# Reordering of the tensor engine's turn: split triangular and Gram products, and a later K product and residual add in the turn with K and B but no A

A Trainium2 kernel in raw Bass, reviewed for correctness before it was run.

## The reference

~~~python
import numpy as np
import jax
import jax.numpy as jnp
def _softmax(x, axis=-1):
    return jax.nn.softmax(x, axis=axis)
def _gelu(x):
    return jax.nn.gelu(x, approximate=True)
def _silu(x):
    return jax.nn.silu(x)
def _sigmoid(x):
    return jax.nn.sigmoid(x)
def _layernorm(x, axis=-1, eps=1e-05):
    m = jnp.mean(x, axis=axis, keepdims=True)
    v = jnp.var(x, axis=axis, keepdims=True)
    return (x - m) / jnp.sqrt(v + eps)
def _scatter_add(tgt, idx, src, axis=0):
    return tgt.at[idx].add(src)
def _segment_sum(src, seg, n):
    return jax.ops.segment_sum(src, seg, n)
kernel_name = 'mk_adj_preln_d2_adj_r2_3ed6f8'
def setup_inputs(seed: int=0):
    np.random.seed(seed)
    _w = jnp.asarray
    def _rec_inputs():
        import jax
        import jax.numpy as jnp
        _gk = jax.random.key(seed)
        x = -0.0003929 + 0.9999 * jax.random.normal(jax.random.fold_in(_gk, 1), (32, 256, 512), jnp.float32)
        _a = jax.random.bernoulli(jax.random.fold_in(_gk, 2), 0.0078125, (256, 256))
        _a = jnp.logical_or(_a, jnp.swapaxes(_a, -1, -2))
        _a = jnp.logical_or(_a, jnp.eye(256, dtype=bool))
        _af = _a.astype(jnp.float32)
        _af = _af * jax.random.uniform(jax.random.fold_in(_gk, 3), (256, 256), jnp.float32, 0.05, 0.198159)
        adj = _af
        return (x, adj)
    x, adj = _rec_inputs()
    def _L0_gnn_setup():
        import jax, jax.numpy as jnp
        import numpy as np
        NEG_SLOPE = 0.01
        key = jax.random.key(seed)
        k1, k2, k3, k4, k5 = jax.random.split(key, 5)
        B, C, N, O = (32, 256, 512, 256)
        x = jax.random.normal(k1, (B, C, N), dtype=jnp.float32)
        wq = jax.random.normal(k2, (C,), dtype=jnp.float32) * (1.0 / np.sqrt(C))
        wk = jax.random.normal(k3, (C,), dtype=jnp.float32) * (1.0 / np.sqrt(C))
        wm = jax.random.normal(k4, (O, C), dtype=jnp.float32) * (1.0 / np.sqrt(C))
        bm = jax.random.normal(k5, (O,), dtype=jnp.float32) * 0.01
        return {'x': x, 'wq': wq, 'wk': wk, 'wm': wm, 'bm': bm}
    _L0_gnn_all = _L0_gnn_setup()
    _L0_gnn_in = {k: v for k, v in _L0_gnn_all.items() if k in ('wq', 'wk', 'bm')}
    del _L0_gnn_all
    def _L1_gnn_setup():
        import jax, jax.numpy as jnp
        import numpy as np
        EPS = 1e-08
        def _row_stochastic_causal(A, causal_mask):
            A = A * causal_mask
            deg = jnp.maximum(A.sum(axis=-1, keepdims=True), EPS)
            return A / deg
        key = jax.random.key(seed)
        k = jax.random.split(key, 5)
        B, N, D = (4, 1024, 512)
        s = 1.0 / np.sqrt(D)
        h = jax.random.normal(k[0], (B, N, D), dtype=jnp.float32)
        W_lang = jax.random.normal(k[1], (D, D), dtype=jnp.float32) * s
        W_grav = jax.random.normal(k[2], (D, D), dtype=jnp.float32) * s
        W_V = jax.random.normal(k[3], (D, D), dtype=jnp.float32) * s
        W_O = jax.random.normal(k[4], (D, D), dtype=jnp.float32) * s
        causal_mask = jnp.tril(jnp.ones((N, N), dtype=jnp.float32))
        gate_logit = jnp.zeros((), jnp.float32)
        log_sigma = jnp.zeros((), jnp.float32)
        return {'h': h, 'causal_mask': causal_mask, 'W_lang': W_lang, 'W_grav': W_grav, 'W_V': W_V, 'W_O': W_O, 'gate_logit': gate_logit, 'log_sigma': log_sigma}
    _L1_gnn_all = _L1_gnn_setup()
    _L1_gnn_in = {k: v for k, v in _L1_gnn_all.items() if k in ('W_lang', 'W_grav', 'W_V', 'W_O', 'gate_logit', 'log_sigma')}
    del _L1_gnn_all
    return {'x': x, 'adj': adj, 'L0_gnn_wq': _L0_gnn_in['wq'], 'L0_gnn_wk': _L0_gnn_in['wk'], 'L0_gnn_bm': _L0_gnn_in['bm'], 'L1_gnn_W_lang': _L1_gnn_in['W_lang'], 'L1_gnn_W_grav': _L1_gnn_in['W_grav'], 'L1_gnn_W_V': _L1_gnn_in['W_V'], 'L1_gnn_W_O': _L1_gnn_in['W_O'], 'L1_gnn_gate_logit': _L1_gnn_in['gate_logit'], 'L1_gnn_log_sigma': _L1_gnn_in['log_sigma']}
def reference(x, adj, L0_gnn_wq, L0_gnn_wk, L0_gnn_bm, L1_gnn_W_lang, L1_gnn_W_grav, L1_gnn_W_V, L1_gnn_W_O, L1_gnn_gate_logit, L1_gnn_log_sigma):
    import jax
    import jax.numpy as jnp
    def _L0_gnn_ref(x, wq, wk, wm, bm):
        import jax, jax.numpy as jnp
        import numpy as np
        NEG_SLOPE = 0.01
        q = jnp.einsum('c,bcn->bn', wq, x)
        k = jnp.einsum('c,bcn->bn', wk, x)
        scores = q[:, None, :] + k[:, :, None]
        scores = jnp.where(scores > 0, scores, NEG_SLOPE * scores)
        att = jax.nn.softmax(scores, axis=-1)
        agg = jnp.einsum('bcn,bmn->bcm', x, att)
        out = jnp.einsum('oc,bcm->bom', wm, agg) + bm[None, :, None]
        return jax.nn.relu(out)
    def _L1_gnn_ref(h, causal_mask, W_lang, W_grav, W_V, W_O, gate_logit, log_sigma):
        import jax, jax.numpy as jnp
        import numpy as np
        EPS = 1e-08
        def _row_stochastic_causal(A, causal_mask):
            A = A * causal_mask
            deg = jnp.maximum(A.sum(axis=-1, keepdims=True), EPS)
            return A / deg
        z_l = jnp.einsum('bnd,ed->bne', h, W_lang)
        z_g = jnp.einsum('bnd,ed->bne', h, W_grav)
        v = jnp.einsum('bnd,ed->bne', h, W_V)
        N = h.shape[-2]
        not_eye = 1.0 - jnp.eye(N, dtype=h.dtype)
        zn = z_l / jnp.maximum(jnp.linalg.norm(z_l, axis=-1, keepdims=True), EPS)
        A_l = jnp.maximum(jnp.einsum('bnd,bmd->bnm', zn, zn), 0.0) * not_eye
        sq = jnp.sum(z_g * z_g, axis=-1, keepdims=True)
        d2 = jnp.maximum(sq + jnp.swapaxes(sq, -1, -2) - 2.0 * jnp.einsum('bnd,bmd->bnm', z_g, z_g), 0.0)
        sigma = jnp.exp(log_sigma)
        A_g = jnp.exp(-d2 / (2.0 * sigma * sigma)) * not_eye
        K_l = _row_stochastic_causal(A_l, causal_mask)
        K_g = _row_stochastic_causal(A_g, causal_mask)
        w_l = jax.nn.sigmoid(gate_logit)
        K = w_l * K_l + (1.0 - w_l) * K_g
        out = jnp.einsum('bnm,bmd->bnd', K, v)
        return jnp.einsum('bnd,ed->bne', out, W_O)
    h = jnp.maximum(_layernorm(x, axis=-1), 0.0)
    x = x + _L0_gnn_ref(h, L0_gnn_wq, L0_gnn_wk, adj, L0_gnn_bm)
    h = jnp.maximum(_layernorm(x, axis=-1), 0.0)
    x = x + _L1_gnn_ref(h, adj, L1_gnn_W_lang, L1_gnn_W_grav, L1_gnn_W_V, L1_gnn_W_O, L1_gnn_gate_logit, L1_gnn_log_sigma)
    return x
_drawn_inputs = setup_inputs
def setup_inputs(seed=0):
    import zlib
    import numpy as np
    out = dict(_drawn_inputs(seed))
    spreads = {}
    factors = {'L0_gnn_wq': 8.0, 'L0_gnn_wk': 8.0, 'L0_gnn_bm': 6.229, 'L1_gnn_W_lang': 4.445}
    for name, (base, spread) in spreads.items():
        noise = np.random.default_rng([zlib.crc32(name.encode()), seed]).standard_normal(out[name].shape)
        drawn = base * np.exp(spread * noise) if base else spread * noise
        out[name] = jnp.asarray(drawn.astype(out[name].dtype))
    for name, factor in factors.items():
        out[name] = (out[name] * factor).astype(out[name].dtype)
    return out
~~~

## The kernel before

This version passed the check below.

Parts that the change does not touch are left out, as marked.

~~~python
from contextlib import ExitStack
import concourse.bass as bass
from concourse import mybir
P = 128
F32 = mybir.dt.float32
F32R = mybir.dt.float32r
ALU = mybir.AluOpType
ACT = mybir.ActivationFunctionType
AX_X = mybir.AxisListType.X
RMAX = bass.bass_isa.ReduceOp.max
SLOPE = 0.01
LN_EPS = 1e-5
EPS = 1e-8
def reached(eng, semaphore, count):
    if not (isinstance(count, int) and count <= 0):
        eng.wait_ge(semaphore, count)
def reached_apart(eng, semaphore, count, passed):
    eng.wait_ge(semaphore, count)
    if not isinstance(count, int):
        eng.sem_inc(passed, 1)
def program(nc, x, adj, wq, wk, bm, w_lang, w_grav, w_v, w_o, gate_logit, log_sigma, out):
    B, C, D = x.shape
    CT = C // P
    DT = D // P
    TRI = [max((d + 1) * P, 2 * P) for d in range(DT)]
    FOLD_ORDER = (0, 3, 1, 2)
    assert C == 2 * P and D == 4 * P and B % 2 == 0 and B >= 4
    x_v = x.rearrange("b (t p) d -> b p t d", p=P)
    out_v = out.rearrange("b (t p) d -> b p t d", p=P)
    with ExitStack() as ctx:
        def sb(name, shape, dt=F32):
            return ctx.enter_context(nc.sbuf_tensor(name, shape, dt))
        def sem(name):
            return ctx.enter_context(nc.semaphore(name))
# ... lines 35 to 50 left out
        tri_lo = sb("tri_lo", [P, 2, DT, D], F32R)
        wvo_hi = sb("wvo_hi", [P, DT, D], F32R)
        wvo_lo = sb("wvo_lo", [P, DT, D], F32R)
        xs = sb("xs", [P, 2, CT, D])
        x2 = sb("x2", [P, 2, CT, D])
# ... lines 56 to 87 left out
        rstd2 = sb("rstd2", [P, CT])
        ht_hi = sb("ht_hi", [P, DT, C], F32R)
        ht_lo = sb("ht_lo", [P, DT, C], F32R)
        t_hi = sb("t_hi", [P, 2, DT, C], F32R)
        t_lo = sb("t_lo", [P, 2, DT, C], F32R)
        y_gram = sb("y_gram", [P, 2, 2, CT, C])
        ys, gram = y_gram[:, 0], y_gram[:, 1]
# ... lines 95 to 107 left out
        bank = ctx.enter_context(nc.psum_tensor("bank", [P, 8, 512], F32))
        def as_weight(buffer):
            return buffer.rearrange("p a (t s) c -> p (a t) (s c)", s=2)
        w_slot = [[y_gram[:, part].rearrange("p k t c -> p k (t c)") for part in range(2)],
                  [lang_grav[:, :, :, :].rearrange("p a t c -> p a (t c)"), x2[:, 1]]]
        w_hi = [as_weight(t_hi[:, :, :, :]), wvo_hi]
        w_lo = [as_weight(t_lo[:, :, :, :]), wvo_lo]
        w_o_hi = [ht_hi[:, :, :].rearrange("p (t s) c -> p t (s c)", s=2), u_hi[:, :, :]]
        w_o_lo = [ht_lo[:, :, :].rearrange("p (t s) c -> p t (s c)", s=2), u_lo[:, :, :]]
        def tri_place(k, d):
            return bank[:, ((4, 4, 5, 6), (0, 0, 1, 3))[k][d], TRI[0] * (d == 1):TRI[0] * (d == 1) + TRI[d]]
# ... lines 119 to 164 left out
        r_rows_ready = sem("r_rows_ready")
        r_rows_copied = sem("r_rows_copied")
        att_made = sems("att_made", 2)
        att_hi_made = sems("att_hi_made", 2)
# ... lines 169 to 190 left out
        t_hi_made = [sems(f"t_hi_made_{k}", 2) for k in range(2)]
        t_split = [sems(f"t_split_{k}", 2) for k in range(2)]
        y_ready = sems("y_ready", 2)
        ys_copied = sems("ys_copied", 2)
        yt_ready = sems("yt_ready", 2)
# ... lines 196 to 213 left out
        k_made = sem("k_made")
        u_ready = sems("u_ready", 2)
        u_copied = sems("u_copied", 2)
        u_split = sems("u_split", 2)
# ... lines 218 to 220 left out
        agg_ready = sems("agg_ready", 2)
        out_made = sems("out_made", 2)
        def low_part(lo, full, hi, done):
            nc.vector.tensor_tensor(lo, full, hi.bitcast(F32), ALU.subtract).then_inc(done, 1)
        def product(dst, pairs, begins=True, ends=True):
            for n, ((lhs_hi, lhs_lo), (rhs_hi, rhs_lo)) in enumerate(pairs):
                nc.tensor.matmul(dst, lhs_lo, rhs_hi, start=(begins and n == 0), stop=False)
                nc.tensor.matmul(dst, lhs_hi, rhs_lo, start=False, stop=False)
                last = nc.tensor.matmul(dst, lhs_hi, rhs_hi, start=False, stop=(ends and n == len(pairs) - 1))
            return last
        def turns(eng, turn):
# ... lines 232 to 240 left out
        def which(i, half):
            if not isinstance(i, int):
                return True, True, True, True
            return tuple(0 <= i + half + ahead < B for ahead in (-1, 0, 1, 2))
        def opens(i):
            return isinstance(i, int) and i < 0
        def dma_count(i, half, ahead):
            return i * 8 + 16 * ((half + ahead) // 2 + 1)
        block = ctx.enter_context(nc.Block())
        @block.sync
        def _(sp):
# ... lines 252 to 264 left out
            def turn(i, half):
                has_k, has_b, _, has_n = which(i, half)
                if has_b and has_n:
                    for ct in range(CT):
                        sp.wait_ge(x2_made[ct], i + (half + 1))
                    sp.dma_start(xs[:, half], x_v[i + (half + 2)]).then_inc(x_loaded[half], 16)
                if has_k:
                    for ct in range(CT):
                        sp.wait_ge(out_made[ct], i + half)
                    sp.dma_start(out_v[i + (half - 1)], x2[:, 1 - half]).then_inc(stored[1 - half], 16)
            turns(sp, turn)
# ... lines 276 to 278 left out
        def _(pool):
# ... lines 280 to 309 left out
            def turn(i, half):
                _, has_b, has_a, has_n = which(i, half)
                b_count, a_count, n_count = i + (half + 1), i + (half + 2), i + (half + 3)
                if has_a:
# ... lines 314 to 318 left out
                    pool.wait_ge(r_split, a_count)
                    nc.gpsimd.tensor_tensor(r_diag[:], ident[:, None, :].to_broadcast([P, 2 * DT, P]),
                                            r_parts[:, :, None].bitcast(F32).to_broadcast([P, 2 * DT, P]),
                                            ALU.mult).then_inc(r_diag_made, 1)
                    pool.wait_ge(att_made[0], a_count)
# ... lines 324 to 340 left out
                if has_b:
# ... lines 342 to 353 left out
                    pool.wait_ge(cols_split, b_count)
                    nc.gpsimd.tensor_tensor(diag[:, 4:8, :], ident[:, None, :].to_broadcast([P, 4, P]),
                                            col_parts[:, 4:8, None].bitcast(F32).to_broadcast([P, 4, P]),
                                            ALU.mult).then_inc(row_diag_made[1], 1)
                if has_a:
# ... lines 359 to 371 left out
        def _(act):
# ... lines 373 to 416 left out
            def turn(i, half):
                has_k, has_b, has_a, has_n = which(i, half)
                k_count, b_count, a_count, n_count = i + half, i + (half + 1), i + (half + 2), i + (half + 3)
                def features_high(h):
                    act.wait_ge(ah_ready[h], a_count)
# ... lines 422 to 427 left out
                if has_b:
                    for h in (1, 0):
                        act.wait_ge(ht_ready[h], b_count)
                        nc.scalar.activation(ht_hi[:, 2 * h:2 * h + 2, :],
                                             bank[:, 4 + 3 * h, :].rearrange("p (t c) -> p t c", t=2),
                                             ACT.Relu).then_inc(ht_hi_made[h], 1)
# ... lines 434 to 441 left out
                def t_high(k, h):
                    act.wait_ge(t_ready[k][h], b_count)
                    nc.scalar.activation(t_hi[:, k, 2 * h:2 * h + 2, :],
                                         bank[:, 4 + 2 * k + h, :].rearrange("p (t c) -> p t c", t=2),
                                         ACT.Copy).then_inc(t_hi_made[k][h], 1)
                def copy_y(k):
                    act.wait_ge(y_ready[k], b_count)
                    nc.scalar.activation(ys[:, k], bank[:, 1 + k, :].rearrange("p (t c) -> p t c", t=CT),
                                         ACT.Copy).then_inc(ys_copied[k], 1)
                if has_b:
                    t_high(0, 1)
                if has_k:
                    act.wait_ge(kt_ready, k_count)
                    nc.scalar.activation(kt_hi[:], bank[:, 6, :].rearrange("p (t c) -> p t c", t=CT),
                                         ACT.Copy).then_inc(kt_hi_made, 1)
                if has_b:
                    t_high(0, 0)
                if has_a:
                    act.wait_ge(r_rows_ready, a_count)
                    nc.scalar.activation(r_rows[:], bank[:, 2, :], ACT.Copy).then_inc(r_rows_copied, 1)
                if opens(i):
                    tri_high(0)
# ... lines 464 to 496 left out
                if has_b:
# ... lines 498 to 502 left out
                    for ct in range(CT):
                        act.wait_ge(u_ready[ct], b_count)
                        nc.scalar.activation(u_hi[:, ct, :], bank[:, 1 + ct, :], ACT.Copy)
                        if has_a:
                            act.wait_ge(x2_made[ct], a_count)
                        nc.scalar.activation(msg[:, ct, :], bank[:, 1 + ct, :], ACT.Copy).then_inc(u_copied[ct], 1)
                if opens(i):
                    for n, d in enumerate(FOLD_ORDER):
                        act.wait_ge(wvo_ready, n + 1)
                        nc.scalar.activation(wvo_hi[:, d, :], bank[:, 4 + d, :], ACT.Copy).then_inc(wvo_hi_made, 1)
            turns(act, turn)
        @block.vector
        def _(dve):
# ... lines 516 to 540 left out
            def weight_low(k):
                for part in range(2):
                    rows = slice(2 * part, 2 * part + 2)
                    dve.wait_ge(w_hi_made[k], part + 1)
                    low_part(w_lo[k % 2][:, rows, :], w_slot[k % 2][part], w_hi[k % 2][:, rows, :], w_lo_made[k])
            def tri_low(k):
                dve.wait_ge(tri_hi_made[k], 1)
                for d in range(DT):
                    src = tri_place(k, d)
                    if d:
                        nc.vector.tensor_tensor(tri_lo[:, k, d, 0:d * P], src[:, 0:d * P],
                                                tri_hi[:, k, d, 0:d * P].bitcast(F32), ALU.subtract)
                    own_block = slice(d * P, (d + 1) * P)
                    last = nc.vector.scalar_tensor_tensor(out=tri_lo[:, k, d, own_block], in0=src[:, own_block],
                                                          scalar=0.5, in1=tri_hi[:, k, d, own_block].bitcast(F32),
# ... lines 556 to 558 left out
            dve.wait_ge(exp_made, 2)
            nc.vector.tensor_scalar(gate[:], gate[:], 1.0, None, ALU.add).then_inc(mix_made, 1)
            nc.vector.tensor_scalar(sigma[:], sigma[:], sigma[:, 0:1], -2.0, ALU.mult, ALU.mult).then_inc(mix_made, 1)
            dve.wait_ge(mix_made, 2)
# ... lines 563 to 571 left out
            def turn(i, half):
                has_k, has_b, has_a, has_n = which(i, half)
                k_count, b_count, a_count, n_count = i + half, i + (half + 1), i + (half + 2), i + (half + 3)
                def features_qk(h):
                    dve.wait_ge(ah_ready[1] if h else ah_hi_made[0], a_count)
                    nc.vector.tensor_copy(qk[:, 2 * h:2 * h + 2, :],
                                          bank[:, 2 * h:2 * h + 2, C:C + 2]).then_inc(qk_copied, 1)
                def features_low(h):
                    if h == 1:
                        dve.wait_ge(ah_hi_made[1], a_count)
                    low_part(ah_lo[:, 2 * h:2 * h + 2, :], bank[:, 2 * h:2 * h + 2, 0:C],
                             ah_hi[:, 2 * h:2 * h + 2, :], ah_split[h])
                if has_k:
                    dve.wait_ge(grav_made, k_count)
                    nc.vector.tensor_tensor(deg[:, 0:2], deg[:, 0:2], cols[:, 0:2], ALU.mult).then_inc(deg_scaled, 1)
                    dve.wait_ge(deg_scaled, k_count)
                    nc.vector.tensor_scalar(deg[:], deg[:], EPS, None, ALU.max).then_inc(deg_clamped, 1)
                    dve.wait_ge(deg_clamped, k_count)
                    nc.vector.tensor_tensor(coef[:, 0:2], mix[:, 0:2], cols[:, 0:2], ALU.mult)
                    nc.vector.reciprocal(deg[:], deg[:]).then_inc(deg_inverted, 1)
                def nodes_low(h):
                    dve.wait_ge(ht_hi_made[h], b_count)
                    nc.vector.scalar_tensor_tensor(
                        out=ht_lo[:, 2 * h:2 * h + 2, :],
                        in0=bank[:, 4 + 3 * h, :].rearrange("p (t c) -> p t c", t=2), scalar=0.0,
                        in1=ht_hi[:, 2 * h:2 * h + 2, :].bitcast(F32),
                        op0=ALU.max, op1=ALU.subtract).then_inc(ht_split[h], 1)
                if has_b:
                    nodes_low(1)
                if has_a:
                    features_qk(0)
                if has_k:
                    dve.wait_ge(deg_inverted, k_count)
                    nc.vector.tensor_tensor(deg[:], deg[:], coef[:], ALU.mult).then_inc(deg_mixed, 1)
                if has_b:
                    nodes_low(0)
                if has_a:
                    features_qk(1)
                    dve.wait_ge(qk_copied, a_count * 2)
                    nc.vector.reduce_max(q_part[:], qk[:, :, 0], AX_X).then_inc(q_part_made, 1)
                if has_k:
                    dve.wait_ge(deg_mixed, k_count)
                    for ct in range(CT):
                        last = nc.vector.tensor_scalar(grav[:, ct, :], grav[:, ct, :], deg[:, 2 + ct:3 + ct], None,
                                                       ALU.mult)
                    last.then_inc(grav_scaled, 1)
                if has_a:
                    dve.wait_ge(q_max_made, a_count)
                    nc.vector.tensor_scalar(q_off[:], qk[:, :, 0], q_max[:, 0:1], None, ALU.subtract)
                    nc.vector.tensor_scalar(k_pos[:], qk[:, :, 1], q_max[:, 0:1], 0.0, ALU.add,
                                            ALU.max).then_inc(qk_off_made, 1)
                if has_k:
                    dve.wait_ge(grav_scaled, k_count)
                    for ct in range(CT):
                        last = nc.vector.scalar_tensor_tensor(
                            out=lang[:, ct, :], in0=lang[:, ct, :], scalar=deg[:, ct:ct + 1], in1=grav[:, ct, :],
                            op0=ALU.mult, op1=ALU.add)
                    last.then_inc(k_made, 1)
                if has_a:
                    features_low(0)
                    features_low(1)
                if opens(i):
                    weight_low(1)
                def t_low(k, h):
                    dve.wait_ge(t_hi_made[k][h], b_count)
                    low_part(t_lo[:, k, 2 * h:2 * h + 2, :],
                             bank[:, 4 + 2 * k + h, :].rearrange("p (t c) -> p t c", t=2),
                             t_hi[:, k, 2 * h:2 * h + 2, :], t_split[k][h])
                if has_b:
                    t_low(0, 1)
                if has_k:
                    dve.wait_ge(kt_hi_made, k_count)
                    low_part(kt_lo[:], bank[:, 6, :].rearrange("p (t c) -> p t c", t=CT), kt_hi[:], kt_split)
                if has_b:
                    t_low(0, 0)
                if has_a:
                    dve.wait_ge(r_rows_copied, a_count)
                    for n in range(DT):
                        last = nc.vector.tensor_scalar(att[:, n, :], r_rows[:], att_c[:, n:n + 1], att_a[:, n:n + 1],
                                                       ALU.mult, ALU.max)
                        if n % 2:
                            last.then_inc(att_made[n // 2], 1)
                if opens(i):
                    tri_low(0)
                if has_b:
                    t_low(1, 1)
                if has_k:
                    for ct in range(CT):
                        dve.wait_ge(agg_ready[ct], k_count)
                        nc.vector.tensor_tensor(x2[:, 1 - half, ct, :], bank[:, ct, :], x2[:, 1 - half, ct, :],
                                                ALU.add).then_inc(out_made[ct], 1)
                if has_a:
                    dve.wait_ge(att_hi_made[0], a_count)
                    low_part(att_lo[:, 0:2, :], att[:, 0:2, :], att_hi[:, 0:2, :], att_split[0])
                if has_n:
                    norm_stats(half, dma_count(i, half, 2))
                if has_b:
                    t_low(1, 0)
                if has_n:
                    aggregate(stats1, mv1, stats1_made, mv1_made, n_count)
                if has_a:
                    dve.wait_ge(att_hi_made[1], a_count)
                    low_part(att_lo[:, 2, :], att[:, 2, :], att_hi[:, 2, :], att_split[1])
                    if opens(i):
                        weight_low(2)
                        tri_low(1)
                    dve.wait_ge(sum_ready, a_count)
                    nc.vector.reciprocal(inv_sum[:], bank[:, 7, :]).then_inc(inv_sum_made, 1)
                def scale_messages(ct):
                    dve.wait_ge(msg_ready[ct], a_count)
                    nc.vector.tensor_tensor(msg[:, ct, :], bank[:, 5 + ct, :], inv_sum[:],
                                            ALU.mult).then_inc(msg_scaled[ct], 1)
                if has_b:
                    for k in range(2):
                        dve.wait_ge(yt_ready[k], b_count)
                        nc.vector.tensor_tensor(gram[:, k], bank[:, 3 + k, :].rearrange("p (t c) -> p t c", t=CT),
                                                ys[:, k], ALU.add).then_inc(gram_made[k], 1)
                    for k in range(2):
                        dve.wait_ge(gram_made[k], b_count)
                        for ct in range(CT):
                            last = nc.vector.scalar_tensor_tensor(
                                out=own[:, 2 * k + ct, :], in0=gram[:, k, ct, ct * P:(ct + 1) * P], scalar=1.0, in1=ident[:],
                                op0=ALU.mult, op1=ALU.mult, accum_out=cols[:, 2 * k + ct:2 * k + ct + 1])
                    last.then_inc(sq_made, 1)
                if has_a:
                    dve.wait_ge(inv_sum_made, a_count)
                    scale_messages(0)
                if has_b:
                    dve.wait_ge(cols_hi_made, b_count)
                    nc.vector.tensor_tensor(diag[:, 0:4, :], ident[:, None, :].to_broadcast([P, 4, P]),
                                            col_parts[:, 0:4, None].bitcast(F32).to_broadcast([P, 4, P]),
                                            ALU.mult).then_inc(row_diag_made[0], 1)
                if opens(i):
                    for t in range(DT):
                        dve.wait_ge(wo_hi_made, t + 1)
                        low_part(w_o_lo[t // 2][:, t % 2, :], bank[:, t, :], w_o_hi[t // 2][:, t % 2, :], wo_split)
                if has_a:
                    scale_messages(1)
                if has_b:
                    dve.wait_ge(rows_ready, b_count)
                    rows = bank[:, 0, :].rearrange("p (k c) -> p k c", k=2)
                    nc.vector.tensor_scalar(g_bias[:], cols[:, 2:4], neg_rate[:, 0:1], None, ALU.mult)
                    nc.vector.scalar_tensor_tensor(
                        out=grav[:], in0=gram[:, 1], scalar=-2.0, in1=rows[:, 1:2, :].to_broadcast([P, CT, C]),
                        op0=ALU.mult, op1=ALU.add).then_inc(dist_made, 1)
                if has_a:
                    par = (half + 1) % 2
                    dve.wait_ge(msg_made[1], a_count)
                    reached(dve, stored[par], dma_count(i, half, -1))
                    nc.vector.tensor_tensor(x2[:, par, 1, :], xs[:, par, 1, :], msg[:, 1, :],
                                            ALU.add).then_inc(x2_made[1], 1)
                    statistics(x2[:, par], stats2, stats2_made, lambda ct: dve.wait_ge(x2_made[ct], a_count))
                    aggregate(stats2, mv2, stats2_made, mv2_made, a_count)
                if has_b:
                    nc.vector.scalar_tensor_tensor(
                        out=lang[:], in0=gram[:, 0], scalar=0.0, in1=rows[:, 0:1, :].to_broadcast([P, CT, C]),
                        op0=ALU.max, op1=ALU.mult).then_inc(relu_made, 1)
                if has_a:
                    dve.wait_ge(rstd2_made, a_count)
                    for ct in range(CT):
                        last = nc.vector.tensor_scalar(normed[:, ct, :], x2[:, par, ct, :], mv2[:, ct, 0:1],
                                                       rstd2[:, ct:ct + 1], ALU.subtract, ALU.mult)
                    last.then_inc(normed_made, 1)
                if has_b:
                    dve.wait_ge(relu_made, b_count)
                    for ct in range(CT):
                        last = nc.vector.scalar_tensor_tensor(
# ... lines 739 to 747 left out
                if opens(i):
                    for n, d in enumerate(FOLD_ORDER):
                        dve.wait_ge(wvo_hi_made, n + 1)
                        low_part(wvo_lo[:, d, :], bank[:, 4 + d, :], wvo_hi[:, d, :], wvo_split)
            turns(dve, turn)
        @block.tensor
        def _(pe):
            def turned(dst, src, done=None):
                last = nc.tensor.transpose(dst, src, ident[:])
                if done is not None:
                    last.then_inc(done, 1)
            pe.wait_ge(ident_made, 2)
            pe.wait_ge(consts_made, 2)
            pe.wait_ge(adj_loaded, 16)
            for c in range(CT):
                for o in range(CT):
                    turned(bank[:, 7, (c * CT + o) * P:(c * CT + o + 1) * P], adj_rows[:, o, c * P:(c + 1) * P],
                           adj_turned if c == o == CT - 1 else None)
            pe.wait_ge(adj_lo_made, 2)
            def triangle(k):
# ... lines 768 to 770 left out
                        pe.wait_ge(ah_split[h], 1)
                for d in range(DT):
                    last = product(tri_place(k, d),
                                   [((w_hi[k][:, t, d * P:(d + 1) * P], w_lo[k][:, t, d * P:(d + 1) * P]),
                                     (w_hi[k][:, t, 0:TRI[d]], w_lo[k][:, t, 0:TRI[d]])) for t in range(DT)])
                last.then_inc(tri_ready[k], 1)
            def turn_w_o():
                pe.wait_ge(tri_split[1], 1)
                pe.wait_ge(r_rows_copied, 1)
                pe.wait_ge(w_loaded[3], 32)
                for t in range(DT):
                    for e in range(DT):
                        turned(bank[:, t, e * P:(e + 1) * P], w_slot[1][e // 2][:, e % 2, t * P:(t + 1) * P],
                               wo_turned if e == DT - 1 else None)
            def fold_weights():
                pe.wait_ge(w_lo_made[2], 2)
                pe.wait_ge(wo_split, DT)
                pe.wait_ge(msg_scaled[0], 1)
                for n, d in enumerate(FOLD_ORDER):
                    if n == 2:
                        pe.wait_ge(msg_scaled[1], 1)
                    product(bank[:, 4 + d, :],
                            [((w_hi[0][:, t, d * P:(d + 1) * P], w_lo[0][:, t, d * P:(d + 1) * P]),
                              (w_o_hi[t // 2][:, t % 2, :], w_o_lo[t // 2][:, t % 2, :])) for t in range(DT)]).then_inc(wvo_ready, 1)
            def turn(i, half):
                has_k, has_b, has_a, _ = which(i, half)
                k_count, b_count, a_count = i + half, i + (half + 1), i + (half + 2)
                def features(h):
                    for n in range(2 * h, 2 * h + 2):
                        nodes = slice(n * P, (n + 1) * P)
                        last = product(bank[:, n, 0:C + 2],
                                       [((h1_hi[:, c, nodes], h1_lo[:, c, nodes]),
                                         (adj_t_hi[:, c, :], adj_t_lo[:, c, :])) for c in range(CT)])
                    last.then_inc(ah_ready[h], 1)
                def tri_product(k, e):
                    h, s = e // 2, e % 2
                    last = product(bank[:, 4 + 2 * k + h, s * C:(s + 1) * C],
                                   [((tri_hi[:, k, d, e * P:(e + 1) * P], tri_lo[:, k, d, e * P:(e + 1) * P]),
                                     (ht_hi[:, d, :], ht_lo[:, d, :])) for d in range(e, DT)])
                    if s == 0:
                        last.then_inc(t_ready[k][h], 1)
                def spread(dst, diagonals):
                    nc.tensor.matmul(dst, ones[:], diagonals[:, 4:8, :].rearrange("p t n -> p (t n)"),
                                     start=True, stop=False)
                    return nc.tensor.matmul(dst, ones[:], diagonals[:, 0:4, :].rearrange("p t n -> p (t n)"),
                                            start=False, stop=True)
                def y_product(k):
                    for t in range(CT):
                        nodes = slice(t * P, (t + 1) * P)
                        last = product(bank[:, 1 + k, t * C:(t + 1) * C],
                                       [((t_hi[:, k, e, nodes], t_lo[:, k, e, nodes]),
                                         (ht_hi[:, e, :], ht_lo[:, e, :])) for e in range(DT)])
                    last.then_inc(y_ready[k], 1)
                def turn_y(k):
                    pe.wait_ge(ys_copied[k], b_count)
                    for t in range(CT):
                        for s in range(CT):
                            turned(bank[:, 3 + k, (t * CT + s) * P:(t * CT + s + 1) * P],
                                   ys[:, k, s, t * P:(t + 1) * P], yt_ready[k] if t == s == CT - 1 else None)
                def messages(ct, first, last):
                    outs = slice(ct * P, (ct + 1) * P)
                    return product(bank[:, 5 + ct, :],
                                   [((ah_hi[:, n, outs], ah_lo[:, n, outs]),
                                     (att_hi[:, n, :], att_lo[:, n, :])) for n in range(first, last)],
                                   begins=first == 0, ends=last == DT)
                def mixed_nodes():
                    for t in range(CT):
                        nodes = slice(t * P, (t + 1) * P)
                        product(bank[:, 1 + t, :],
                                [((ht_hi[:, d, nodes], ht_lo[:, d, nodes]),
                                  (wvo_hi[:, d, :], wvo_lo[:, d, :])) for d in range(DT)]).then_inc(u_ready[t], 1)
                if has_a:
                    pe.wait_ge(h1_split, a_count)
                    if has_k:
                        pe.wait_ge(relu_made, k_count)
                        pe.wait_ge(u_copied[0], k_count)
                    features(0)
                if has_b:
                    pe.wait_ge(normed_made, b_count)
                    if isinstance(i, int) and i + half == 0:
                        pe.wait_ge(wvo_split, DT)
                    for h in (1, 0):
                        for s in range(2):
                            d = 2 * h + s
                            for t in range(CT):
                                turned(bank[:, 4 + 3 * h, (s * CT + t) * P:(s * CT + t + 1) * P],
                                       normed[:, t, d * P:(d + 1) * P], ht_ready[h] if s == t == 1 else None)
                if has_a:
                    if has_k:
                        pe.wait_ge(u_copied[1], k_count)
                    features(1)
                if opens(i):
                    triangle(0)
                if has_b:
                    pe.wait_ge(ht_split[1], b_count)
                    tri_product(0, 3)
                    tri_product(0, 2)
                    pe.wait_ge(ht_split[0], b_count)
                    tri_product(0, 1)
                    tri_product(0, 0)
                if has_k:
                    pe.wait_ge(k_made, k_count)
                    for t in range(CT):
                        for s in range(CT):
                            turned(bank[:, 6, (t * CT + s) * P:(t * CT + s + 1) * P],
                                   lang[:, s, t * P:(t + 1) * P], kt_ready if t == s == CT - 1 else None)
                if has_b:
                    tri_product(1, 3)
                    tri_product(1, 2)
                if has_a:
                    pe.wait_ge(r_diag_made, a_count)
                    pe.wait_ge(ah_split[1], a_count)
                    spread(bank[:, 2, :], r_diag).then_inc(r_rows_ready, 1)
                if opens(i):
                    triangle(1)
                if has_k:
                    pe.wait_ge(kt_split, k_count)
                    pe.wait_ge(u_split[1], k_count)
                    if has_a:
                        pe.wait_ge(ah_split[0], a_count)
                    for t in range(CT):
                        nodes = slice(t * P, (t + 1) * P)
                        product(bank[:, t, :],
                                [((kt_hi[:, m, nodes], kt_lo[:, m, nodes]),
                                  (u_hi[:, m, :], u_lo[:, m, :])) for m in range(CT)]).then_inc(agg_ready[t], 1)
                if has_b:
                    tri_product(1, 1)
                    tri_product(1, 0)
                    for h in range(2):
                        pe.wait_ge(t_split[0][h], b_count)
                    if has_k:
                        pe.wait_ge(out_made[1], k_count)
                    y_product(0)
                    pe.wait_ge(t_split[1][1], b_count)
                if has_a:
                    pe.wait_ge(sum_split, a_count)
                    nc.tensor.matmul(bank[:, 7, :], ones[:], sum_lo[:], start=True, stop=False)
                    nc.tensor.matmul(bank[:, 7, :], ones[:], sum_hi[:], start=False, stop=True).then_inc(sum_ready, 1)
                if has_b:
                    pe.wait_ge(t_split[1][0], b_count)
                    if has_a:
                        pe.wait_ge(r_rows_copied, a_count)
                    y_product(1)
                    turn_y(0)
                if opens(i):
                    pe.wait_ge(tri_split[0], 1)
                if has_a:
                    pe.wait_ge(att_split[0], a_count)
                    messages(0, 0, 1)
                if has_b:
                    turn_y(1)
                if has_a:
                    pe.wait_ge(att_split[1], a_count)
                    pe.wait_ge(att_tail_split, a_count)
                    messages(0, 1, DT).then_inc(msg_ready[0], 1)
                    if opens(i):
                        turn_w_o()
                    messages(1, 0, DT).then_inc(msg_ready[1], 1)
                if has_b:
                    if not has_a:
                        mixed_nodes()
                    for part in range(2):
                        pe.wait_ge(row_diag_made[part], b_count)
                    spread(bank[:, 0, :], diag).then_inc(rows_ready, 1)
                    if has_a:
                        mixed_nodes()
                if opens(i):
                    fold_weights()
            turns(pe, turn)
_INS = ["x", "adj", "L0_gnn_wq", "L0_gnn_wk", "L0_gnn_bm", "L1_gnn_W_lang", "L1_gnn_W_grav", "L1_gnn_W_V",
        "L1_gnn_W_O", "L1_gnn_gate_logit", "L1_gnn_log_sigma"]
def kernel(**inputs):
    import numpy as _np
    import concourse.bacc as _bacc
    from concourse import mybir as _mybir
    from concourse.bass_utils import run_bass_kernel_spmd as _run
    nc = _bacc.Bacc("TRN2", target_bir_lowering=False, num_devices=1)
    arrays, args = {}, []
    for name in _INS:
        a = _np.ascontiguousarray(inputs[name])
        if a.ndim == 0:
            a = a.reshape(1)
        arrays[f"in_{name}"] = a
        args.append(nc.dram_tensor(f"in_{name}", a.shape, _mybir.dt.from_np(a.dtype), kind="ExternalInput").ap())
    shape = inputs["x"].shape
    args.append(nc.dram_tensor("out_x", shape, _mybir.dt.float32, kind="ExternalOutput").ap())
    program(nc, *args)
    r = _run(nc, [arrays], core_ids=[0])
    return r.results[0]["out_x"]
~~~

## The change

The change keeps the tensor engine supplied with work while it waits for other engines. The last step of one triangular product now follows the transposes of the mixing matrix, and the second Gram product is cut so that its first part runs before the attention-sum matmuls. In the turn with a K and a B stage but no A stage left, the product with K and its residual add move behind the Gram work, to fill the wait for the diagonals. The mixed-node product then takes one place for all turns, after the row spread.

~~~diff
--- before.py
+++ after.py
@@ -654,13 +654,16 @@
                 if opens(i):
                     tri_low(0)
                 if has_b:
                     t_low(1, 1)
-                if has_k:
+                k_late = has_k and has_b and not has_a
+                def add_residual():
                     for ct in range(CT):
                         dve.wait_ge(agg_ready[ct], k_count)
                         nc.vector.tensor_tensor(x2[:, 1 - half, ct, :], bank[:, ct, :], x2[:, 1 - half, ct, :],
                                                 ALU.add).then_inc(out_made[ct], 1)
+                if has_k and not k_late:
+                    add_residual()
                 if has_a:
                     dve.wait_ge(att_hi_made[0], a_count)
                     low_part(att_lo[:, 0:2, :], att[:, 0:2, :], att_hi[:, 0:2, :], att_split[0])
                 if has_n:
@@ -700,8 +703,10 @@
                     dve.wait_ge(cols_hi_made, b_count)
                     nc.vector.tensor_tensor(diag[:, 0:4, :], ident[:, None, :].to_broadcast([P, 4, P]),
                                             col_parts[:, 0:4, None].bitcast(F32).to_broadcast([P, 4, P]),
                                             ALU.mult).then_inc(row_diag_made[0], 1)
+                if k_late:
+                    add_residual()
                 if opens(i):
                     for t in range(DT):
                         dve.wait_ge(wo_hi_made, t + 1)
                         low_part(w_o_lo[t // 2][:, t % 2, :], bank[:, t, :], w_o_hi[t // 2][:, t % 2, :], wo_split)
@@ -801,27 +806,30 @@
                         last = product(bank[:, n, 0:C + 2],
                                        [((h1_hi[:, c, nodes], h1_lo[:, c, nodes]),
                                          (adj_t_hi[:, c, :], adj_t_lo[:, c, :])) for c in range(CT)])
                     last.then_inc(ah_ready[h], 1)
-                def tri_product(k, e):
+                def tri_product(k, e, first=None, last_d=DT):
                     h, s = e // 2, e % 2
+                    first = e if first is None else first
                     last = product(bank[:, 4 + 2 * k + h, s * C:(s + 1) * C],
                                    [((tri_hi[:, k, d, e * P:(e + 1) * P], tri_lo[:, k, d, e * P:(e + 1) * P]),
-                                     (ht_hi[:, d, :], ht_lo[:, d, :])) for d in range(e, DT)])
-                    if s == 0:
+                                     (ht_hi[:, d, :], ht_lo[:, d, :])) for d in range(first, last_d)],
+                                   begins=first == e, ends=last_d == DT)
+                    if s == 0 and last_d == DT:
                         last.then_inc(t_ready[k][h], 1)
                 def spread(dst, diagonals):
                     nc.tensor.matmul(dst, ones[:], diagonals[:, 4:8, :].rearrange("p t n -> p (t n)"),
                                      start=True, stop=False)
                     return nc.tensor.matmul(dst, ones[:], diagonals[:, 0:4, :].rearrange("p t n -> p (t n)"),
                                             start=False, stop=True)
-                def y_product(k):
-                    for t in range(CT):
-                        nodes = slice(t * P, (t + 1) * P)
-                        last = product(bank[:, 1 + k, t * C:(t + 1) * C],
-                                       [((t_hi[:, k, e, nodes], t_lo[:, k, e, nodes]),
-                                         (ht_hi[:, e, :], ht_lo[:, e, :])) for e in range(DT)])
-                    last.then_inc(y_ready[k], 1)
+                def y_product(k, t, first, last_e):
+                    nodes = slice(t * P, (t + 1) * P)
+                    last = product(bank[:, 1 + k, t * C:(t + 1) * C],
+                                   [((t_hi[:, k, e, nodes], t_lo[:, k, e, nodes]),
+                                     (ht_hi[:, e, :], ht_lo[:, e, :])) for e in range(first, last_e)],
+                                   begins=first == 0, ends=last_e == DT)
+                    if t == CT - 1 and last_e == DT:
+                        last.then_inc(y_ready[k], 1)
                 def turn_y(k):
                     pe.wait_ge(ys_copied[k], b_count)
                     for t in range(CT):
                         for s in range(CT):
@@ -832,14 +840,8 @@
                     return product(bank[:, 5 + ct, :],
                                    [((ah_hi[:, n, outs], ah_lo[:, n, outs]),
                                      (att_hi[:, n, :], att_lo[:, n, :])) for n in range(first, last)],
                                    begins=first == 0, ends=last == DT)
-                def mixed_nodes():
-                    for t in range(CT):
-                        nodes = slice(t * P, (t + 1) * P)
-                        product(bank[:, 1 + t, :],
-                                [((ht_hi[:, d, nodes], ht_lo[:, d, nodes]),
-                                  (wvo_hi[:, d, :], wvo_lo[:, d, :])) for d in range(DT)]).then_inc(u_ready[t], 1)
                 if has_a:
                     pe.wait_ge(h1_split, a_count)
                     if has_k:
                         pe.wait_ge(relu_made, k_count)
@@ -866,25 +868,27 @@
                     tri_product(0, 3)
                     tri_product(0, 2)
                     pe.wait_ge(ht_split[0], b_count)
                     tri_product(0, 1)
-                    tri_product(0, 0)
+                    tri_product(0, 0, 0, DT - 1)
                 if has_k:
                     pe.wait_ge(k_made, k_count)
                     for t in range(CT):
                         for s in range(CT):
                             turned(bank[:, 6, (t * CT + s) * P:(t * CT + s + 1) * P],
                                    lang[:, s, t * P:(t + 1) * P], kt_ready if t == s == CT - 1 else None)
                 if has_b:
+                    tri_product(0, 0, DT - 1, DT)
                     tri_product(1, 3)
                     tri_product(1, 2)
                 if has_a:
                     pe.wait_ge(r_diag_made, a_count)
                     pe.wait_ge(ah_split[1], a_count)
                     spread(bank[:, 2, :], r_diag).then_inc(r_rows_ready, 1)
                 if opens(i):
                     triangle(1)
-                if has_k:
+                k_late = has_k and has_b and not has_a
+                def k_product():
                     pe.wait_ge(kt_split, k_count)
                     pe.wait_ge(u_split[1], k_count)
                     if has_a:
                         pe.wait_ge(ah_split[0], a_count)
@@ -892,49 +896,60 @@
                         nodes = slice(t * P, (t + 1) * P)
                         product(bank[:, t, :],
                                 [((kt_hi[:, m, nodes], kt_lo[:, m, nodes]),
                                   (u_hi[:, m, :], u_lo[:, m, :])) for m in range(CT)]).then_inc(agg_ready[t], 1)
+                if has_k and not k_late:
+                    k_product()
                 if has_b:
                     tri_product(1, 1)
                     tri_product(1, 0)
                     for h in range(2):
                         pe.wait_ge(t_split[0][h], b_count)
-                    if has_k:
+                    if has_k and not k_late:
                         pe.wait_ge(out_made[1], k_count)
-                    y_product(0)
+                    for t in range(CT):
+                        y_product(0, t, 0, DT)
                     pe.wait_ge(t_split[1][1], b_count)
+                    pe.wait_ge(t_split[1][0], b_count)
+                    if has_a:
+                        pe.wait_ge(r_rows_copied, a_count)
+                    y_product(1, 0, 0, 1)
                 if has_a:
                     pe.wait_ge(sum_split, a_count)
                     nc.tensor.matmul(bank[:, 7, :], ones[:], sum_lo[:], start=True, stop=False)
                     nc.tensor.matmul(bank[:, 7, :], ones[:], sum_hi[:], start=False, stop=True).then_inc(sum_ready, 1)
                 if has_b:
-                    pe.wait_ge(t_split[1][0], b_count)
-                    if has_a:
-                        pe.wait_ge(r_rows_copied, a_count)
-                    y_product(1)
+                    y_product(1, 0, 1, DT)
+                    y_product(1, 1, 0, DT)
                     turn_y(0)
                 if opens(i):
                     pe.wait_ge(tri_split[0], 1)
                 if has_a:
                     pe.wait_ge(att_split[0], a_count)
                     messages(0, 0, 1)
                 if has_b:
                     turn_y(1)
+                if k_late:
+                    k_product()
                 if has_a:
                     pe.wait_ge(att_split[1], a_count)
                     pe.wait_ge(att_tail_split, a_count)
                     messages(0, 1, DT).then_inc(msg_ready[0], 1)
                     if opens(i):
                         turn_w_o()
                     messages(1, 0, DT).then_inc(msg_ready[1], 1)
                 if has_b:
-                    if not has_a:
-                        mixed_nodes()
                     for part in range(2):
                         pe.wait_ge(row_diag_made[part], b_count)
+                    if k_late:
+                        for t in range(CT):
+                            pe.wait_ge(out_made[t], k_count)
                     spread(bank[:, 0, :], diag).then_inc(rows_ready, 1)
-                    if has_a:
-                        mixed_nodes()
+                    for t in range(CT):
+                        nodes = slice(t * P, (t + 1) * P)
+                        product(bank[:, 1 + t, :],
+                                [((ht_hi[:, d, nodes], ht_lo[:, d, nodes]),
+                                  (wvo_hi[:, d, :], wvo_lo[:, d, :])) for d in range(DT)]).then_inc(u_ready[t], 1)
                 if opens(i):
                     fold_weights()
             turns(pe, turn)
 _INS = ["x", "adj", "L0_gnn_wq", "L0_gnn_wk", "L0_gnn_bm", "L1_gnn_W_lang", "L1_gnn_W_grav", "L1_gnn_W_V",
~~~

## The check

The check is the build for the chip, then a run in the instruction-level simulator with its race detector on. The run must end, and the outputs must be finite and agree with the reference within bounds. The ways it can end:

A. it passes
B. a data race: two accesses to the same memory (SBUF, PSUM or DRAM) that nothing orders, a PSUM bank conflict among them
C. a semaphore race: a wait that different increments can meet, or an increment or clear that is not ordered with a wait and can change what the wait sees
D. deadlock or hang: instructions wait on each other for ever, whether the build finds the cycle, the simulator stops, or the run times out
E. NaN or inf turns up in an output or on the way
F. wrong values: finite, but they differ from the reference by more than the check allows
G. a read of memory that was never written or still holds another tile's data, or an access out of bounds
H. the build refuses the kernel: no space, an operand or instruction that the hardware rules do not allow, or a check of the builder such as low-precision accumulation
I. the chip stops the program with an error

## The review, before the run

B is 32. `which` gives `k_late` only in the turn with i + half = 31: K for batch 30, B for batch 31, no A. The other turns keep the old position of `k_product`.

**Bank 6 in the late turn (least trust).**
- PE transposes `lang` into all 512 columns of `bank[:, 6, :]` and raises `kt_ready`.
- ACT then reads the bank into `kt_hi`. DVE reads it again for `kt_lo` and raises `kt_split`.
- `tri_product(1, 1)` and `tri_product(1, 0)` write `bank[:, 4 + 2 * k + h, ...]` with k=1 and h=0. That is bank 6, columns 256–511 and then 0–255.
- Before the change, `pe.wait_ge(kt_split, k_count)` stood between the transposes and these writes, because the K product ran in between. That wait is now inside `k_product()`, which the late turn calls only after `turn_y(1)`.
- From the transposes to `tri_product(1, 1)`, PE now issues `tri_product(0, 0, DT - 1, DT)`, `tri_product(1, 3)` and `tri_product(1, 2)`. These are 3 + 3 + 6 = 12 matmuls, with no wait among them. The `r_diag_made` and `ah_split` waits need `has_a`, and `triangle(1)` needs `opens(i)`.
- The last PE waits before this point are `ht_split[0]` and `k_made`. Both precede the transposes, so neither can imply that bank 6 was read. `t_split[0][h]` would imply it for h=0, since DVE runs `t_low(0, 0)` after `kt_lo`. PE waits for it only after both writes to bank 6.
- The PE writes are therefore unordered against the ACT read and the DVE read of one bank. The DVE read is itself a second step, after `kt_hi_made`. The Trainium skill's PSUM page says a matmul write and a ScalarE or VectorE access to one bank and quadrant at once is a collision that the hardware does not arbitrate. Twelve matmuls of delay are timing, not an order.

**Banks 0 and 1 in the late turn.**
- `y_product(0, ...)` now reaches bank 1 before `k_product`. The old contents, batch 30's mixed nodes, were read by ACT before its `ht_hi` instructions of this turn. PE has waited `ht_split`, so this is safe.
- `k_product` overwrites bank 1 after `turn_y(0)` waited `ys_copied[0]`: safe.
- Bank 0 was last read by DVE ahead of `relu_made`, and `k_made` follows that: safe.
- `spread` into bank 0 and the mixed nodes into bank 1 follow both `out_made[t]` waits: safe.
- Bank 2 is covered by `ys_copied[1]`.

**Operands held longer.** `u_hi` and `u_lo` are next rewritten after `u_ready`, which PE raises after `k_product`. `kt_hi` and `kt_lo` are rewritten only in the next turn. `x2[:, 1 - half]` has no writer from the A stage here, and the store waits for `out_made`.

**Counts.** `agg_ready` and `out_made` still rise once per batch and half. `t_ready[0][0]` rises only in the piece with `last_d == DT`. `y_ready[k]` rises only at t=1 with `last_e == DT`.

**Split accumulations.** The open group of `tri_product(0, 0)` is in bank 4, and the transposes in between go to bank 6. The open group of `y_product(1, 0, 0, 1)` is in bank 2, and the sum matmuls go to bank 7. No other start flag clears either bank, and the continuations pass `begins=False`.

**Deadlock.**
- DVE does `t_low(1, 0)` before it waits for `sum_ready`, so the earlier `t_split[1][0]` wait should close no cycle. Part of the ACT code is not shown.
- In the late turn DVE raises `row_diag_made[0]` before it waits for `agg_ready`. PE issues `k_product` before it waits for either diagonal.

**Numerics, shapes and build.** Operands and the order of sums within each group are unchanged. No buffer or shape is new.

The bank 6 reuse is closed by no line. A race detector should report it in the late turn, before any comparison of values.

A 4%, B 88%, C 1%, D 2%, E 0.5%, F 3%, G 0.5%, H 0.5%, I 0.5%.

Forecast: B

## The result

The version failed with a data race.

~~~text
PsumBankConflict: PSUM bank conflict (core 0): Activation READ(bank) and the earlier PE WRITE(bank) both use PSUM bank 6, partitions 0-31, and nothing orders them: the earlier instruction is PE instruction #7016 and engine Activation is only synchronized with PE instructions through #6997. Two engines may not access one 2048-byte PSUM bank within the same 32-partition quadrant at the same time, reads included and whether or not their bytes overlap (here partitions 0-127 on PE and 0-127 on Activation): the bank is one single-ported RAM per partition and the hardware does not arbitrate. On trn2 the NEFF runs to completion and NRT reports TRAINIUM_NC_ERROR_TYPE_PSUM_COLLISION (NRT_EXEC_COMPLETED_WITH_ERR, code 1004), a colliding read can return corrupted data and a colliding Activation or DVE write is mostly dropped; measured for every pairing of a PE write, an Activation read or write and a DVE read or write in one block, clean across quadrants and across banks. Order the two with a semaphore wait, or put them on different banks. (neuron-cc's scheduler fences such pairs, in a pass concourse does not run; Tile serializes the accesses to each PSUM bank.)
Prior Instruction I-3104 :  PE Matmult out=[dt.float32@bank_set+3328:[[4096, 128], [1, 256]]] in=[dt.float32r@ht_hi_set+768:[[1024, 128], [1, 256]], dt.float32r@tri_lo_set+3712:[[4096, 128], [1, 128]]] start_tensor_calc=False stop_tensor_calc=False tile_size=(128, 128) tile_position=(0, 0) 
Current Instruction I-860 : ACT Activation wait:S[kt_ready]>=31 out=[dt.float32r@kt_hi_set:[[512, 128], [1, 512]]] in=[dt.float32@bank_set+3072:[[4096, 128], [1, 512]], 0, 1, 0] func=ActivationFunctionType.Copy  update:S[kt_hi_made]++1
~~~

## The repair

A later version passed the same check. Against the failing version:

~~~diff
--- before.py
+++ after.py
@@ -894,18 +894,20 @@
                         pe.wait_ge(ah_split[0], a_count)
                     for t in range(CT):
                         nodes = slice(t * P, (t + 1) * P)
                         product(bank[:, t, :],
                                 [((kt_hi[:, m, nodes], kt_lo[:, m, nodes]),
                                   (u_hi[:, m, :], u_lo[:, m, :])) for m in range(CT)]).then_inc(agg_ready[t], 1)
                 if has_k and not k_late:
                     k_product()
                 if has_b:
+                    if k_late:
+                        pe.wait_ge(kt_split, k_count)
                     tri_product(1, 1)
                     tri_product(1, 0)
                     for h in range(2):
                         pe.wait_ge(t_split[0][h], b_count)
                     if has_k and not k_late:
                         pe.wait_ge(out_made[1], k_count)
                     for t in range(CT):
                         y_product(0, t, 0, DT)
                     pe.wait_ge(t_split[1][1], b_count)
~~~

## Why

**The fault.** In the turn with K and B but no A, PE reuses PSUM bank 6 without waiting for the engines that still read it.

- PE transposes `lang` into `bank[:, 6, ...]`, and the last transpose raises `kt_ready`.
- ACT waits for `kt_ready`, copies all 512 columns of bank 6 into `kt_hi` and raises `kt_hi_made`.
- DVE then reads the same bank for `kt_lo` and raises `kt_split`.
- `tri_product(1, 1)` and `tri_product(1, 0)` write `bank[:, 4 + 2 * k + h, ...]` with k=1, h=0, which is bank 6 again.

Before the change, the K product stood between the transposes and those two calls. It opened with `pe.wait_ge(kt_split, k_count)`. That wait served its own operands and also protected bank 6.

The change moves it into `k_product()`, which runs after `turn_y(1)` when `k_late` holds. No other PE wait from the transposes to `tri_product(1, 1)` covers the reads in that turn: the `r_diag_made` and `ah_split` waits need `has_a`.

**The message, counted out.**
- The ACT instruction waits for `kt_ready` at 31, so `k_count = i + half = 31`. With B = 32, `which` gives K (batch 30) and B (batch 31) but no A there, so `k_late` is true. ACT reads from `bank` offset 3072 = 6·512, 512 columns.
- The PE instruction writes at 3328 = 6·512 + 256, which is s=1. Its `ht_hi` offset 768 = 3·256 gives d=3. Its `tri_lo` offset 3712 = 2048 + 3·512 + 128 gives k=1, d=3, e=1. It is the first matmul of pair d=3 in `tri_product(1, 1)`, the seventh of that call's nine.
- After the last transpose come 3 matmuls for `tri_product(0, 0, DT - 1, DT)`, 3 for `tri_product(1, 3)` and 6 for `tri_product(1, 2)`. The seventh of the next call is number 12 + 7 = 19.
- 7016 − 6997 = 19. So #6997 fits the transpose that raised `kt_ready`, and nothing later on PE before the `t_split[0][h]` waits is ordered with the ACT read.

The first matmul of `tri_product(1, 1)` begins a group and overwrites columns 256–511. These are the columns from which `kt_hi[:, 1]` is made, so the transposed K of batch 30 can be lost whether or not the two accesses coincide.

**The repair.** Its two lines put `pe.wait_ge(kt_split, k_count)` under `if k_late:` directly before `tri_product(1, 1)`.
- DVE raises `kt_split` with the instruction that reads bank 6, and issues it only after `dve.wait_ge(kt_hi_made, k_count)`. One wait therefore orders both readers before the write. This cures the reuse; it does not merely quiet the check.
- It closes no cycle. DVE's step ahead of `kt_lo` is `t_low(0, 1)`, which needs `t_ready[0][1]`. `tri_product(0, 2)` raises that before the transposes.
- The wait inside `k_product()` stays and is then already met in the late turn.
- The other turns with K and B need no new line, since there `k_product()` with its wait still precedes `tri_product(1, 1)`.

The later residual add, the split Gram product, the split `tri_product(0, 0)` and the moved mixed-node product remain as they were, and that version passed. They are not the cause.

**Not settled.** The message does not say why the detector names the seventh matmul rather than the first, nor why the ACT read came after it. The matching DVE read is exposed in the same way but is not in the message. How far the outputs would have been off, and what the extra PE wait costs in time, is not run.

## On a chip

Yes, if the accesses meet in time, since nothing in the code orders them; no chip run is shown. The Trainium skill's PSUM page says that a matmul write overlapping a ScalarE or VectorE access to the same bank and quadrant is not arbitrated: the run ends with status 1004 and reads can return wrong data. By the code, even a write that does not coincide can overwrite the transposed K before ACT or DVE has read it, so batch 30 could come out wrong; how often the timing would allow this on a chip is not run.

## The review in hindsight

The review named the right letter, bank, turn and cause. The deciding step was to ask what the moved wait had protected besides its own operands: "That wait is now inside `k_product()`, which the late turn calls only after `turn_y(1)`."

It then listed the PE work between the transposes and the rewrite, found 12 matmuls with no wait, and refused to count that delay as an order. The tool's two numbers agree with that count: 19 instructions apart is 12 plus the seventh matmul of `tri_product(1, 1)`.

It also tried the waits that might have stood in for the lost one, and saw that `t_split[0][h]` comes only after both writes to bank 6. The places it judged safe, banks 0, 1 and 2 and the split accumulation groups, stand unchanged in the version that passed. The run shows no real flaw in it.

## What to carry to other kernels

When a block that begins with a semaphore wait is moved later, list every write that used to come after that wait, not only the operands the block itself reads. A wait for "operand split" can also be the only thing that frees a PSUM bank for reuse. Check each special turn on its own, since here the steady turns kept the wait ahead of the reuse and only one turn lost it. Intervening matmuls are delay, not order: the bank needs a wait that covers its last reader on every engine.
